# Three message-passing layers of a graph network over 400,000 edges

A Trainium2 kernel in raw Bass, and a series of changes to it. Each change is traced through the code, then its result is given.

A setup block loads weights, node features and edge data, clears the accumulators in DRAM, normalises the edge vectors into `rhat` and splits float32 tables into three bf16 parts. `edge_pass` then walks `NG` = 625 groups of 640 edges, five slots per turn, and `pipelined` runs each engine's steps with a lag in groups. The sync engine loads a slot, the tensor engine forms edge weights in PSUM, the vector engine multiplies and reduces them into messages, and the tensor engine sums messages with equal destination. In the scatter form ScalarE copies the sums out and GPSIMD adds them to the accumulators by indirect DMA. Semaphores that count finished groups order the engines, and `node_stage` turns the accumulators into the next layer's node table or, after layer 2, into `out`.

## The inputs

The reference program's inputs, by name, type and shape:

~~~text
x: float32 [12500, 16]
src: int32 [400000]
dst: int32 [400000]
edge_attr_16: float32 [400000, 16]
edge_attr_3: float32 [400000, 3]
edge_attr_48: float32 [400000, 48]
edge_type_90: int32 [400000]
L0_gnn_fc0_w1: float32 [48, 48]
L0_gnn_fc0_b1: float32 [48]
L0_gnn_fc0_w2: float32 [48, 320]
L0_gnn_fc0_b2: float32 [320]
L0_gnn_fc1_w1: float32 [48, 48]
L0_gnn_fc1_b1: float32 [48]
L0_gnn_fc1_w2: float32 [48, 320]
L0_gnn_fc1_b2: float32 [320]
L0_gnn_bn0_gs: float32 [16]
L0_gnn_bn0_bs: float32 [16]
L0_gnn_bn0_gv: float32 [4]
L0_gnn_bn1_gs: float32 [16]
L0_gnn_bn1_bs: float32 [16]
L1_gnn_Ws: float32 [16, 16]
L1_gnn_Wa: float32 [1, 48]
L1_gnn_weight: float32 [30, 16, 16]
L1_gnn_w_comp: float32 [90, 30]
~~~

## The kernel

This version passes the check below. Parts that the changes do not touch are left out, as marked.

~~~python
from contextlib import ExitStack
import concourse.bass as bass
from concourse import mybir
FP32 = mybir.dt.float32
BF16 = mybir.dt.bfloat16
U16 = mybir.dt.uint16
I32 = mybir.dt.int32
ALU = mybir.AluOpType
ACT = mybir.ActivationFunctionType
AX = mybir.AxisListType
P = 128
N = 12500
E = 400000
NT = E // P
G = 5
U = 5
GE = G * P
NG = NT // G
TURNS = NG // U
NS, NV = 16, 4
DE = 3 * NS
DH = 2 * DE
J = NS + NV
W = NS * J
R, NB = 90, 30
BLK = (N + P - 1) // P
NPAD = BLK * P
LAST = N - (BLK - 1) * P
ROWS = NPAD + P
F0, F1 = 32, 16
EPS = 1e-5
BATCHES = [(0, 2), (2, 5)]
BANK = 512
BATCH = 14
ROWS_AT = G * F0
def need(eng, sem, value):
    if isinstance(value, int) and value <= 0:
        return
    eng.wait_ge(sem, value)
def pipelined(eng, steps):
    peeled = 1 + any(lag for lag, _ in steps)
    def turn_of(it):
        for u in range(U):
            for lag, step in steps:
                turn, slot = it + (u - lag) // U, (u - lag) % U
                if isinstance(turn, int) and turn < 0:
                    continue
                step(turn, slot)
    for it in range(peeled):
        turn_of(it)
    with eng.Fori(peeled, TURNS) as it:
        turn_of(it)
    for u in range(max(lag for lag, _ in steps)):
        for lag, step in steps:
            if lag > u:
                step(TURNS + (u - lag) // U, (u - lag) % U)
def build(nc, x, eaT, he, ev, indices, dst_cols, dst_first, meta, w1, b1, w2, bn0, bn1, ws, wa, basis, comp, out):
    ctx = ExitStack()
    with ctx:
        def sb(name, shape, dt=FP32, on=ctx):
            return on.enter_context(nc.sbuf_tensor(name, shape, dt))
        def ps(name, shape, on=ctx):
            return on.enter_context(nc.psum_tensor(name, shape, FP32))
        def sem(name, on=ctx):
            return on.enter_context(nc.semaphore(name))
        def dram(name, shape, dt=FP32):
            return nc.dram_tensor(name, shape, dt, kind="Internal").ap()
# ... lines 68 to 84 left out
        diff_i = sb("diff_i", [P, P], I32)
        places_i = sb("places_i", [P, P], I32)
        places = sb("places", [P, P])
        eye = sb("eye", [F0, F0])
        mask = sb("mask", [P, BLK])
        node_i = sb("node_i", [P, BLK], I32)
        w1_sb = sb("w1_sb", [P, DH])
        b1_sb = sb("b1_sb", [DH, 1])
        w2_sb = sb("w2_sb", [P, 2, W])
        bn0_sb = sb("bn0_sb", [P, 2 * NS + NV])
        bn1_sb = sb("bn1_sb", [P, 2 * NS])
        ws_sb = sb("ws_sb", [NS, NS])
        wa_sb = sb("wa_sb", [NS, 3])
        wa_rep = sb("wa_rep", [NS, 3, P])
        u_all = sb("u_all", [P, 3, NS])
        rel_parts = sb("rel_parts", [P, 3, (NS + 1) * NS], BF16)
        rhat = sb("rhat", [P, NT, 3])
        x_sb = sb("x_sb", [P, BLK, NS])
        x1_sb = sb("x1_sb", [P, BLK, NS])
        inv_count = sb("inv_count", [P, BLK])
        first = sb("first", [P, NG], I32)
        minus_node = sb("minus_node", [P, NG])
        from_first = sb("from_first", [P, NT])
        dest_all = sb("dest_all", [P, NT], I32)
        outside = sb("outside", [P, 1], I32)
        def split_rows(chain, src, parts, rest):
            chain(nc.vector.tensor_copy(parts[:, :, 0, :], src))
            chain(nc.vector.tensor_tensor(rest[0], src, parts[:, :, 0, :], ALU.subtract))
# ... lines 113 to 115 left out
        with ExitStack() as st:
# ... lines 117 to 160 left out
            def _(sp):
                def load(dst, src):
                    sp.dma_start(dst, src).then_inc(loaded, 16)
                    n_loads[0] += 1
                for k in range(3):
                    sp.dma_start(long_sb[:, k, :], indices[k:k + 1, :].rearrange("a (p c) -> (a p) c", p=P)).then_inc(long_in, 16)
                sp.dma_start(ev_sb[:], ev).then_inc(ev_in, 16)
                load(w1_sb[:], w1)
                load(b1_sb[:], b1)
                load(w2_sb[:], w2)
                load(bn0_sb[:], bn0.partition_broadcast(P))
                load(bn1_sb[:], bn1.partition_broadcast(P))
                load(ws_sb[:], ws)
                load(wa_sb[:], wa)
                load(basis_sb[:], basis)
                load(comp_sb[:], comp)
                load(x_sb[:, 0:BLK - 1, :], x[0:(BLK - 1) * P, :].rearrange("(b p) f -> p b f", p=P))
                sp.wait_ge(zeroed, 2)
                load(x_sb[0:LAST, BLK - 1, :], x[(BLK - 1) * P:N, :])
                load(first[:], dst_first.partition_broadcast(P))
                load(dst_sb, dst_cols)
                sp.wait_ge(shortened, 1)
                for k in range(3):
                    sp.dma_start(short[k:k + 1, :].rearrange("a (p c) -> (a p) c", p=P), short_sb[:, k, :]).then_inc(short_out, 16)
                for a in acc0 + acc1 + acc2:
                    width = ROWS * a.shape[1] // P
                    sp.dma_start(a.rearrange("(p r) f -> p (r f)", p=P), zeros[:, 0:width]).then_inc(cleared, 16)
                sp.wait_ge(rel_copied, 1)
                sp.dma_start(rel_flat.rearrange("(i r o) -> r i o", i=NS, r=R),
                             rel_p[:].rearrange("r (i o) -> r i o", i=NS)).then_inc(rel_out, 16)
                sp.wait_ge(rel_out, 16)
                sp.dma_start(rel_io[:], rel_flat.rearrange("(r i o) -> r i o", r=R, i=NS)).then_inc(rel_in, 16)
                sp.wait_ge(loaded, 16 * n_loads[0])
                sp.dma_start(x_tab[0:NPAD, :].rearrange("(b p) f -> p b f", p=P), x_sb[:]).then_inc(x_out, 16)
                sp.dma_start(x_tab[NPAD:ROWS, :], zeros[:, 0:NS]).then_inc(x_out, 16)
                sp.dma_start(sv_tab[NPAD:ROWS, :], zeros[:, 0:F0]).then_inc(x_out, 16)
                sp.wait_ge(cleared, 16 * 3 * G)
                sp.wait_ge(split, 1)
                sp.dma_start(x_parts[0:NPAD, :].rearrange("(b p) f -> p b f", p=P),
                             x_split.rearrange("p b k f -> p b (k f)")).then_inc(x_out, 16)
                no_parts = zeros[:, 0:3 * F0 // 2].bitcast(BF16)
                sp.dma_start(x_parts[NPAD:ROWS, :], no_parts[:, 0:3 * NS]).then_inc(x_out, 16)
                sp.dma_start(sv_parts[NPAD:ROWS, :], no_parts).then_inc(x_out, 16)
                sp.wait_ge(short_out, 16 * 3)
                sp.wait_ge(x_out, 16 * 6)
            @block.gpsimd
            def _(pool):
                nc.gpsimd.iota(diff_i[:], pattern=[[1, P]], base=0, channel_multiplier=-1)
                nc.gpsimd.iota(places_i[:], pattern=[[1, P]], base=0, channel_multiplier=0)
                nc.gpsimd.iota(lane_i[:], pattern=[[0, 1]], base=0, channel_multiplier=1)
                nc.gpsimd.iota(spare_i[:], pattern=[[0, 1]], base=NPAD, channel_multiplier=1)
                nc.gpsimd.iota(node_i[:], pattern=[[P, BLK]], base=0, channel_multiplier=1).then_inc(iotas, 1)
            @block.vector
            def _(dve):
                done = [0]
                def chain(ins):
                    ins.then_inc(step, 1)
                    done[0] += 1
                    dve.wait_ge(step, done[0])
                nc.vector.memset(zeros[:], 0.0).then_inc(zeroed, 1)
                nc.vector.memset(x_sb[:, BLK - 1, :], 0.0).then_inc(zeroed, 1)
                nc.vector.memset(ones[:], 1.0)
                nc.vector.memset(rel_parts[:], 0.0)
                dve.wait_ge(iotas, 1)
                nc.vector.tensor_scalar(upper[:], diff_i[:], 0.0, None, ALU.is_ge)
                nc.vector.tensor_copy(lane[:], lane_i[:])
                nc.vector.tensor_copy(places[:], places_i[:])
                nc.vector.tensor_scalar(eye[:], diff_i[0:F0, 0:F0], 0.0, None, ALU.is_equal)
                dve.wait_ge(long_in, 16 * 3)
                nc.vector.tensor_copy(short_sb[:], long_sb).then_inc(shortened, 1)
                nc.vector.tensor_copy(spare[:], spare_i[:])
                nc.vector.tensor_scalar(mask[:], node_i[:], float(N), None, ALU.is_lt)
                dve.wait_ge(loaded, 16 * n_loads[0])
                nc.vector.tensor_copy(wa_rep[:], wa_sb[:, :].unsqueeze(2).broadcast_to([NS, 3, P])).then_inc(wa_ready, 1)
                split_rows(chain, x_sb[:], x_split, x_rest)
                nc.vector.drain().then_inc(split, 1)
                by_group = lambda a: a.rearrange("p (n g) -> p n g", g=G)
                chain(nc.vector.tensor_tensor(by_group(from_first[:]), by_group(dst_sb),
                                              first[:, :].unsqueeze(2).broadcast_to([P, NG, G]), ALU.subtract))
                nc.vector.tensor_scalar(minus_node[:], first[:], lane[:], -1.0, ALU.add, ALU.mult)
                chain(nc.vector.tensor_scalar(away[:], from_first[:], 0.0, None, ALU.is_lt))
                chain(nc.vector.reduce_sum(n_out[:, 0:1], away[:], AX.X))
                chain(nc.vector.tensor_scalar(away[:], from_first[:], float(P - 1), None, ALU.is_gt))
                chain(nc.vector.reduce_sum(n_out[:, 1:2], away[:], AX.X))
                nc.vector.tensor_tensor(n_out[:, 2:3], n_out[:, 0:1], n_out[:, 1:2], ALU.add).then_inc(counted, 1)
                dve.wait_ge(out_total, 1)
                nc.vector.tensor_copy(outside[:], ps_out[:])
                dve.wait_ge(ev_in, 16)
                chain(nc.vector.tensor_tensor(rhat[:], ev_sb[:], ev_sb[:], ALU.mult))
                nc.vector.reduce_sum(len2[:], rhat[:], AX.X).then_inc(squared, 1)
                dve.wait_ge(products, 1)
                nc.vector.tensor_copy(rel_p[:], ps_rel[:]).then_inc(rel_copied, 1)
                chain(nc.vector.tensor_copy(u_all[:], ps_u[:]))
                dve.wait_ge(rooted, 1)
                chain(nc.vector.tensor_scalar(inv, root, 1e-30, None, ALU.add))
                chain(nc.vector.reciprocal(inv, inv))
                chain(nc.vector.tensor_tensor(inv, inv, len2[:], ALU.mult))
                chain(nc.vector.tensor_tensor(root, root, inv, ALU.add))
                chain(nc.vector.tensor_scalar(root, root, 0.5, 1e-12, ALU.mult, ALU.add))
                chain(nc.vector.reciprocal(inv, root))
                nc.vector.tensor_tensor(rhat[:], ev_sb[:], inv.unsqueeze(2).broadcast_to([P, NT, 3]), ALU.mult)
                dve.wait_ge(rel_in, 16)
                nc.vector.tensor_copy(rel_oi[:, 1:, :], rel_io[:].rearrange("r i o -> r o i"))
                chain(nc.vector.tensor_copy(rel_oi[:, 0, :], u_all[0:R, 0, :]))
                flat = rel_oi[:].rearrange("r o i -> r (o i)")
                chain(nc.vector.tensor_copy(rel_parts[0:R, 0, :], flat))
                chain(nc.vector.tensor_tensor(rest[:, 0, :], flat, rel_parts[0:R, 0, :], ALU.subtract))
                chain(nc.vector.tensor_copy(rel_parts[0:R, 1, :], rest[:, 0, :]))
                chain(nc.vector.tensor_tensor(rest[:, 1, :], rest[:, 0, :], rel_parts[0:R, 1, :], ALU.subtract))
                chain(nc.vector.tensor_copy(rel_parts[0:R, 2, :], rest[:, 1, :]))
            @block.scalar
            def _(act):
                act.wait_ge(squared, 1)
                nc.scalar.activation(root, len2[:], ACT.Sqrt).then_inc(rooted, 1)
            @block.tensor
            def _(pe):
                pe.wait_ge(wa_ready, 1)
                nc.tensor.matmul(ps_rel[:], comp_sb[:], basis_sb[:], start=True, stop=True)
                for k in range(3):
                    mm = nc.tensor.matmul(ps_u[:, k, :], wa_rep[:, k, :], ws_sb[:], start=True, stop=True)
                mm.then_inc(products, 1)
                pe.wait_ge(counted, 1)
                nc.tensor.matmul(ps_out[:], ones[:], n_out[:, 2:3], start=True, stop=True).then_inc(out_total, 1)
        def pass_semaphores(layer, st):
            named = lambda what, layers=(0, 1, 2): sem(f"{what}_{layer}", st) if layer in layers else None
            in_ready = [named(f"in_ready{u}") for u in range(U)]
            rows_ready = [named(f"rows_ready{u}") for u in range(U)]
            hidden_out = [named(f"hidden_out{u}", (0,)) for u in range(U)]
            added = [named(f"added{g}") for g in range(G)]
            preset = named("preset")
            passed = named("passed")
            hid_mm = named("hid_mm", (0,))
            hid_ready = named("hid_ready", (0, 2))
            w_done = named("w_done")
            mult_done = named("mult_done")
            same_ready = named("same_ready")
            msg_ready = named("msg_ready")
            summed = named("summed")
            sums_taken = named("sums_taken")
            dest_ready = named("dest_ready")
            last_ready = named("last_ready", (0, 2))
            offset_ready = named("offset_ready", (0, 2))
            turned = named("turned", (1, 2))
            filled = named("filled", (1, 2))
            reduced = named("reduced", (0, 2))
            att_ready = named("att_ready", (2,))
            measured = named("measured", (0, 1))
            reads_ready = named("reads_ready", (0, 1))
            rows_mm = named("rows_mm", (0, 1))
            rows_taken = named("rows_taken", (0, 1))
            placed = named("placed", (2,))
            turned_up = named("turned_up", (2,))
            block_taken = named("block_taken", (2,))
            table_out = named("table_out", (2,))
            return (in_ready, rows_ready, hidden_out, added, preset, passed, hid_mm, hid_ready, w_done, mult_done,
                    same_ready, msg_ready, summed, sums_taken, dest_ready, last_ready, offset_ready, turned, filled,
                    reduced, att_ready, measured, reads_ready, rows_mm, rows_taken, placed, turned_up, block_taken, table_out)
        def edge_pass(layer, windowed, semaphores):
            (in_ready, rows_ready, hidden_out, added, preset, passed, hid_mm, hid_ready, w_done, mult_done,
             same_ready, msg_ready, summed, sums_taken, dest_ready, last_ready, offset_ready, turned, filled,
             reduced, att_ready, measured, reads_ready, rows_mm, rows_taken, placed, turned_up, block_taken, table_out) = semaphores
            conv = layer < 2
            gw = (NS, F0, NS)[layer]
# ... lines 324 to 333 left out
            with ExitStack() as st:
# ... lines 335 to 352 left out
                if by_window:
                    targets = sb(name("targets"), [P, U, GE], U16, on=st)
                    distance = sb(name("distance"), [P, GE], on=st)
                    reads = sb(name("reads"), [P, U, GE], BF16, on=st)
                    window = sb(name("window"), [P, U, 3, gw], BF16, on=st)
                if conv:
                    hid = sb(name("hid"), [P, U, GE], on=st)
                    turn_prod = sb(name("turn_prod"), [P, U, G, 3 * NV], on=st)
                else:
                    types = sb(name("types"), [P, U, GE], U16, on=st)
                    onehot = sb(name("onehot"), [P, U, GE], BF16, on=st)
                    he_sb = sb(name("he_sb"), [P, U, G, NS], on=st)
                    he_prod = sb(name("he_prod"), [P, U, G, NS], on=st)
                    edge = sb(name("edge"), [P, U, G], on=st)
                    att = sb(name("att"), [P, U, G], on=st)
                if layer == 0:
                    feat = sb(name("feat"), [P, U, GE], on=st)
                    ps_h = ps(name("ps_h"), [DH, 2, BANK], on=st)
                block = st.enter_context(nc.Block())
                dests = 2 if layer == 0 else 1
                loads = 3 + (layer == 2) + 2 * by_window - into_window
                @block.sync
                def _(sp):
                    def load(turn, u):
                        n = turn * U + u
                        if layer == 0:
                            need(sp, hid_mm, n - U + 1)
                        if layer == 1:
                            need(sp, w_done, 2 * (n - U + 1))
                            sp.sem_inc(passed)
                        if not conv:
                            need(sp, hid_ready, n - U + 1)
                            need(sp, turned, n - U + 1)
                        if by_window:
                            need(sp, rows_mm, n - U + 1)
                        if find_dests:
                            need(sp, offset_ready, n - U + 1)
                        elif not into_window:
                            need(sp, same_ready, n - U + 1)
                        sp.sem_inc(passed)
                        if not by_window:
                            need(sp, mult_done, 2 * (n - U + 1))
                            sp.sem_inc(passed)
                        e0 = n * GE
                        sp.dma_start(idx[:, u], meta[bass.ds(n, 1)].rearrange("a p k g -> (a p) k g")).then_inc(in_ready[u], 16)
                        if layer == 0:
                            sp.dma_start(feat[0:DE, u, :], eaT[:, bass.ds(e0, GE)]).then_inc(in_ready[u], 16)
                        elif layer == 1:
                            sp.dma_start(hid[0:DE, u, :], hidden1[:, bass.ds(e0, GE)]).then_inc(in_ready[u], 16)
                        else:
                            sp.dma_start(he_sb[:, u], he[bass.ds(n, 1)].rearrange("a p g f -> (a p) g f")).then_inc(in_ready[u], 16)
                            sp.dma_start(types[:, u, :], short[2:3, bass.ds(e0, GE)].partition_broadcast(P)).then_inc(in_ready[u], 16)
                        if by_window:
                            sp.dma_start(targets[:, u, :], short[1:2, bass.ds(e0, GE)].partition_broadcast(P)).then_inc(in_ready[u], 16)
                            base = sp.value_load(first[0:1, bass.ds(n, 1)], min_val=0, max_val=N - 1)
                            sp.dma_start(window[:, u].rearrange("p k f -> p (k f)"),
                                         (x_parts, sv_parts)[layer][bass.ds(base, P), :]).then_inc(in_ready[u], 16)
                        if not into_window:
                            sp.dma_start(keys[:, u, :], short[key:key + 1, bass.ds(e0, GE)].partition_broadcast(P)).then_inc(in_ready[u], 16)
                    def store_hidden(turn, u):
                        n = turn * U + u
                        need(sp, hid_ready, n + 1)
                        sp.sem_inc(passed)
                        sp.dma_start(hidden1[:, bass.ds(n * GE, GE)], hid[DE:DH, u, :]).then_inc(hidden_out[u], 16)
                    need(sp, preset, 1)
                    pipelined(sp, [(0, load)] + ([(2, store_hidden)] if layer == 0 else []))
                    if layer == 0:
                        for u in range(U):
                            sp.wait_ge(hidden_out[u], 16 * TURNS)
                    if into_window:
                        sp.wait_ge(block_taken, BLK // BATCH)
                        sp.dma_start(acc[0][0:NPAD, :].rearrange("(b p) f -> p b f", p=P), table_rows).then_inc(table_out, 16)
                        sp.wait_ge(table_out, 16)
                @block.gpsimd
                def _(pool):
                    def gather(turn, u):
                        n = turn * U + u
                        need(pool, in_ready[u], 16 * loads * (turn + 1))
                        need(pool, mult_done, 2 * (n - U + 1))
                        pool.sem_inc(passed)
                        for g in range(G):
                            nc.gpsimd.indirect_dma_start(
                                out=rows[:, u, g, :], out_offset=None, in_=table,
                                in_offset=bass.IndirectOffsetOnAxis(ap=idx[:, u, frm, g:g + 1], axis=0),
                            ).then_inc(rows_ready[u], 16)
                    def add(turn, u):
                        n = turn * U + u
                        need(pool, sums_taken, n + 1)
                        need(pool, dest_ready, (n + 1) * dests)
                        for g in range(G):
                            need(pool, added[g], 16 * n)
                            pool.sem_inc(passed)
                            nc.gpsimd.indirect_dma_start(
                                out=acc[g], out_offset=bass.IndirectOffsetOnAxis(ap=dest[:, u, g:g + 1], axis=0),
                                in_=sums[:, u, g, :], in_offset=None, compute_op=ALU.add,
                            ).then_inc(added[g], 16)
                    pipelined(pool, ([] if by_window else [(0, gather)]) + ([] if into_window else [(4, add)]))
                    if not into_window:
                        for g in range(G):
                            pool.wait_ge(added[g], 16 * NG)
                @block.tensor
                def _(pe):
                    def hidden(turn, u):
# ... lines 456 to 459 left out
                        for c in range(2):
                            mm = nc.tensor.matmul(ps_h[:, c, 0:GE // 2], w1_sb[:],
                                                  feat[:, u, c * (GE // 2):(c + 1) * (GE // 2)], start=True, stop=True)
                        mm.then_inc(hid_mm, 1)
                    def read_window(turn, u):
                        n = turn * U + u
# ... lines 466 to 469 left out
                        for g in range(G):
                            for k in range(3):
                                mm = nc.tensor.matmul(ps_sum[:, ROWS_AT + g * gw:ROWS_AT + (g + 1) * gw],
                                                      reads[:, u, g * P:(g + 1) * P], window[:, u, k, :], start=k == 0, stop=k == 2)
                        mm.then_inc(rows_mm, 1)
                    def weights(turn, u, g):
                        n = turn * U + u
# ... lines 477 to 528 left out
                def _(act):
                    def find_reads(turn, u):
                        n = turn * U + u
                        need(act, in_ready[u], 16 * loads * (turn + 1))
                        need(act, reads_ready, n)
                        nc.scalar.activation(distance[:], targets[:, u, :], ACT.Abs,
                                             bias=minus_node[:, bass.ds(n, 1)]).then_inc(measured, 1)
                        need(act, measured, n + 1)
                        need(act, rows_mm, n - U + 1)
                        nc.scalar.activation(reads[:, u, :], distance[:], ACT.Relu, bias=ones[:, 0:1],
                                             scale=-1.0).then_inc(reads_ready, 1)
                    def relu(turn, u):
                        n = turn * U + u
                        need(act, hid_mm, n + 1)
                        need(act, w_done, 2 * (n - U + 1))
                        need(act, hidden_out[u], 16 * turn)
                        nc.scalar.activation(hid[0:DH, u, :].rearrange("p (c e) -> p c e", c=2), ps_h[:, :, 0:GE // 2],
                                             ACT.Relu, bias=b1_sb[:]).then_inc(hid_ready, 1)
                    def take_rows(turn, u):
                        n = turn * U + u
                        need(act, rows_mm, n + 1)
                        need(act, summed, n - 2)
                        need(act, mult_done, 2 * (n - U + 1))
                        nc.scalar.activation(rows[:, u].rearrange("p g f -> p (g f)"), ps_sum[:, ROWS_AT:ROWS_AT + G * gw],
                                             ACT.Copy).then_inc(rows_taken, 1)
                    def take_sums(turn, u):
                        n = turn * U + u
                        need(act, summed, n + 1)
                        for g in range(G):
                            need(act, added[g], 16 * (n - U + 1))
                        nc.scalar.activation(sums[:, u].rearrange("p g f -> p (g f)"), ps_sum[:, 0:G * fw],
                                             ACT.Copy).then_inc(sums_taken, 1)
                        if find_dests:
                            need(act, offset_ready, n + 1)
                            nc.scalar.activation(dest[:, u, :], later[:, u, :], ACT.Identity, bias=spare[:]).then_inc(dest_ready, 1)
                        if layer == 0:
                            nc.scalar.activation(dest_all[:, bass.ds(n * G, G)], later[:, u, :], ACT.Identity,
                                                 bias=spare[:]).then_inc(dest_ready, 1)
                        if layer == 1:
                            nc.scalar.activation(dest[:, u, :], dest_all[:, bass.ds(n * G, G)], ACT.Copy).then_inc(dest_ready, 1)
                    need(act, preset, 1)
                    steps = ([(0, find_reads)] if by_window else []) + ([(1, relu)] if layer == 0 else [])
                    steps += ([(1, take_rows)] if by_window else []) + ([] if into_window else [(4, take_sums)])
                    if steps:
                        pipelined(act, steps)
                @block.vector
                def _(dve):
                    if conv:
                        nc.vector.memset(hid[0:DH, :, :], 0.0)
                        nc.vector.memset(hid[DH:P, :, :], 1.0)
                    if layer == 0:
                        nc.vector.memset(feat[:], 0.0)
                        nc.vector.memset(msg[:, :, :, J + 3 * NV:J + 3 * NV + 1], 1.0)
                        nc.vector.memset(msg[:, :, :, J + 3 * NV + 1:], 0.0)
                    if into_window:
                        nc.vector.memset(table_sb[:], 0.0)
                    nc.vector.drain().then_inc(preset, 1)
                    need(dve, preset, 1)
                    def find_same(turn, u):
                        n = turn * U + u
                        need(dve, in_ready[u], 16 * loads * (turn + 1))
                        need(dve, summed, n - U + 1)
                        if find_dests:
                            need(dve, dest_ready, (n - U + 1) * dests)
                            for g in range(G):
                                ins = nc.vector.scalar_tensor_tensor(
                                    out=same[:, u, g, :], in0=keys[:, u, g * P:(g + 1) * P], scalar=idx[:, u, to, g:g + 1],
                                    in1=upper[:], op0=ALU.is_equal, op1=ALU.mult, accum_out=later[:, u, g:g + 1])
                        else:
                            ins = nc.vector.tensor_tensor(same[:, u], keys[:, u, :].rearrange("p (g e) -> p g e", g=G),
                                                          idx[:, u, to, :].unsqueeze(2).broadcast_to([P, G, P]), ALU.is_equal)
                        ins.then_inc(same_ready, 1)
                    def find_last(turn, u):
                        n = turn * U + u
                        need(dve, same_ready, n + 1)
                        nc.vector.tensor_scalar(last[:, u, :], later[:, u, :], 1.0, None, ALU.is_equal).then_inc(last_ready, 1)
                    def find_offset(turn, u):
                        n = turn * U + u
                        need(dve, last_ready, n + 1)
                        nc.vector.scalar_tensor_tensor(out=later[:, u, :], in0=idx[:, u, to, :], scalar=spare[:], in1=last[:, u, :],
                                                       op0=ALU.subtract, op1=ALU.mult).then_inc(offset_ready, 1)
                    def find_place(turn, u):
                        n = turn * U + u
# ... lines 612 to 615 left out
                        ins.then_inc(same_ready, 1)
                    def place(turn, u):
                        n = turn * U + u
                        base = dve.value_load(first[0:1, bass.ds(n, 1)], min_val=0, max_val=N - 1)
                        part = table_sb[:, bass.ds(base, P)]
                        need(dve, placed, n)
                        need(dve, summed, n + 1)
                        nc.vector.tensor_tensor(part, ps_sum[0:fw, 0:P], part, ALU.add).then_inc(placed, 1)
                    def find_type(turn, u):
                        n = turn * U + u
                        need(dve, in_ready[u], 16 * loads * (turn + 1))
                        need(dve, w_done, 2 * (n - U + 1))
                        nc.vector.tensor_scalar(onehot[:, u, :], types[:, u, :], lane[:], None,
                                                ALU.is_equal).then_inc(hid_ready, 1)
                    def edge_products(turn, u):
                        nc.vector.tensor_tensor(he_prod[:, u], he_sb[:, u],
                                                u_all[:, 1:2, :].broadcast_to([P, G, NS]), ALU.mult).then_inc(turned, 1)
                    def edge_sums(turn, u):
                        need(dve, turned, turn * U + u + 1)
                        nc.vector.reduce_sum(edge[:, u, :], he_prod[:, u], AX.X).then_inc(filled, 1)
                    def rows_here(turn, u):
                        n = turn * U + u
                        if by_window:
                            need(dve, rows_taken, n + 1)
                        else:
                            need(dve, rows_ready[u], 16 * G * (turn + 1))
                    def directions(n):
                        return rhat[:, bass.ds(n * G, G), :].unsqueeze(2).broadcast_to([P, G, NV, 3])
                    def along_products(turn, u):
                        n = turn * U + u
                        rows_here(turn, u)
                        nc.vector.tensor_tensor(turn_prod[:, u].rearrange("p g (k c) -> p g k c", c=3),
                                                rows[:, u, :, J:F0].rearrange("p g (k c) -> p g k c", c=3),
                                                directions(n), ALU.mult).then_inc(turned, 1)
                    def along_sums(turn, u):
                        need(dve, turned, turn * U + u + 1)
                        nc.vector.reduce_sum(rows[:, u, :, NS:J], turn_prod[:, u].rearrange("p g (k c) -> p g k c", c=3),
                                             AX.X).then_inc(filled, 1)
                    def multiply(turn, u, b):
                        n = turn * U + u
# ... lines 656 to 661 left out
                        nc.vector.tensor_tensor(
# ... lines 663 to 665 left out
                            ALU.mult).then_inc(mult_done, 1)
                    def multiply_first(turn, u):
                        multiply(turn, u, 0)
                    def multiply_second(turn, u):
                        multiply(turn, u, 1)
                    def reduce(turn, u):
                        n = turn * U + u
                        need(dve, mult_done, 2 * (n + 1))
                        need(dve, summed, n - U + 1)
                        nc.vector.reduce_sum(msg[:, u, :, 0:nj], prod[:, u].rearrange("p g (j i) -> p g j i", i=ni),
                                             AX.X).then_inc(msg_ready if layer == 1 else reduced, 1)
                    def vectors(turn, u):
                        n = turn * U + u
                        need(dve, reduced, n + 1)
                        nc.vector.tensor_tensor(msg[:, u, :, J:J + 3 * NV].rearrange("p g (k c) -> p g k c", c=3),
                                                msg[:, u, :, 0:NV].unsqueeze(3).broadcast_to([P, G, NV, 3]),
                                                directions(n), ALU.mult).then_inc(msg_ready, 1)
                    def attention(turn, u):
                        n = turn * U + u
                        need(dve, reduced, n + 1)
                        need(dve, filled, n + 1)
                        nc.vector.tensor_tensor(att[:, u, :], msg[:, u, :, 0], edge[:, u, :], ALU.add).then_inc(att_ready, 1)
                    def attend(turn, u):
                        n = turn * U + u
                        need(dve, att_ready, n + 1)
                        nc.vector.tensor_tensor(msg[:, u, :, nj:], msg[:, u, :, 1:nj],
                                                att[:, u, :].unsqueeze(2).broadcast_to([P, G, NS]),
                                                ALU.mult).then_inc(msg_ready, 1)
                    if layer == 0:
                        pipelined(dve, [(0, find_same), (2, vectors), (0, multiply_first), (0, find_last), (0, multiply_second),
                                        (0, find_offset), (1, reduce)])
                    elif layer == 1:
                        pipelined(dve, [(0, along_products), (0, find_same), (0, along_sums), (1, reduce),
                                        (0, multiply_first), (0, multiply_second)])
                    else:
                        pipelined(dve, [(0, find_type), (0, edge_products)] + ([(0, find_place)] if into_window else [(0, find_same)])
                                  + [(0, edge_sums)] + ([(3, place)] if into_window else []) + [(2, attend), (0, multiply_first)]
                                  + ([] if into_window else [(0, find_last)]) + [(0, multiply_second)]
                                  + ([] if into_window else [(0, find_offset)]) + [(1, reduce), (1, attention)])
                    if into_window:
                        for k in range(BLK // BATCH):
                            need(dve, turned_up, k + 1)
                            nc.vector.tensor_copy(table_rows[:, k * BATCH:(k + 1) * BATCH, :].rearrange("p b f -> p (b f)"),
                                                  ps_w[:, k % G, 0:BATCH * F0]).then_inc(block_taken, 1)
        def node_stage(layer):
            fw = (F0, F1, F0)[layer]
            acc = (acc0, acc1, acc2)[layer]
            with ExitStack() as st:
# ... lines 714 to 740 left out
                def _(sp):
                    for g in range(G):
                        sp.dma_start(parts[:, g], acc[g][0:NPAD, :].rearrange("(b p) f -> p b f", p=P)).then_inc(in_ready, 16)
                    sp.wait_ge(finished, 1)
                    if layer == 0:
                        sp.dma_start(sv_tab[0:NPAD, :].rearrange("(b p) f -> p b f", p=P), y[:]).then_inc(stored, 16)
                        sp.dma_start(sv_parts[0:NPAD, :].rearrange("(b p) f -> p b f", p=P),
                                     sv_split.rearrange("p b k f -> p b (k f)")).then_inc(stored, 16)
                        sp.wait_ge(stored, 32)
                    elif layer == 1:
                        sp.dma_start(x1_tab.rearrange("(b p) f -> p b f", p=P), x1_sb[:]).then_inc(stored, 16)
                        sp.wait_ge(stored, 16)
                    else:
                        sp.dma_start(out[0:(BLK - 1) * P, :].rearrange("(b p) f -> p b f", p=P),
                                     y[:, 0:BLK - 1, 0:NS]).then_inc(stored, 16)
                        sp.dma_start(out[(BLK - 1) * P:N, :], y[0:LAST, BLK - 1, 0:NS]).then_inc(stored, 16)
                        sp.wait_ge(stored, 32)
                @block.tensor
                def _(pe):
                    for k in range(n_tot):
                        pe.wait_ge(partial, k + 1)
                        nc.tensor.matmul(ps_t[:, k, 0:F0], ones[:], row[:, 0, :], start=True, stop=True).then_inc(total, 1)
                @block.scalar
                def _(act):
                    for k, (square_of, root_of) in enumerate(rounds):
                        act.wait_ge(square, k + 1)
                        nc.scalar.activation(root_of, square_of, ACT.Sqrt).then_inc(rooted, 1)
# ... lines 768 to 770 left out
                    def chain(ins):
                        ins.then_inc(step, 1)
                        done[0] += 1
                        dve.wait_ge(step, done[0])
                    def over_nodes(part, k):
                        nc.vector.drain().then_inc(partial, 1)
                        dve.wait_ge(total, k + 1)
# ... lines 778 to 785 left out
                    def rows_of(a, n=None):
                        return a.unsqueeze(1).broadcast_to([P, BLK, a.shape[-1]])
# ... lines 788 to 861 left out
def kernel(x, src, dst, edge_attr_16, edge_attr_3, edge_attr_48, edge_type_90, L0_gnn_fc0_w1, L0_gnn_fc0_b1, L0_gnn_fc0_w2,
# ... lines 863 to 866 left out
    from concourse.bass_utils import run_bass_kernel_spmd as run
    def tiles(a):
        return a.reshape(NT, P, *a.shape[1:]).swapaxes(0, 1)
    def groups(a):
        return a.reshape(NG, G, P).transpose(0, 2, 1)
    def second(w, b, by_output):
        w = np.concatenate([w, np.zeros((DH - DE, W), np.float32), b[None], np.zeros((P - DH - 1, W), np.float32)], 0)
        wa, wb = w[:, :NS * NS].reshape(-1, NS, NS), w[:, NS * NS:]
        if by_output:
            wb = wb.reshape(-1, NS, NV)
            return np.concatenate([wb, wa], 2).transpose(0, 2, 1).reshape(-1, W)
        wb = wb.reshape(-1, NV, NS)
        return np.concatenate([wa, wb], 1).transpose(0, 2, 1).reshape(-1, W)
# ... lines 880 to 882 left out
    ins = {
        "x": x,
        "eaT": edge_attr_48.T,
        "he": edge_attr_16.reshape(NG, G, P, NS).transpose(0, 2, 1, 3),
        "ev": tiles(edge_attr_3),
        "indices": np.stack([src, dst, edge_type_90]),
        "dst_cols": tiles(dst),
        "dst_first": dst[None, ::GE],
        "meta": np.stack([groups(dst), groups(src)], 2),
        "w1": np.concatenate([np.concatenate([f(L0_gnn_fc0_w1), f(L0_gnn_fc1_w1)], 1), np.zeros((P - DE, DH), np.float32)], 0),
        "b1": np.concatenate([f(L0_gnn_fc0_b1), f(L0_gnn_fc1_b1)])[:, None],
        "w2": np.stack([second(f(L0_gnn_fc0_w2), f(L0_gnn_fc0_b2), True), second(f(L0_gnn_fc1_w2), f(L0_gnn_fc1_b2), False)], 1),
        "bn0": np.concatenate([f(L0_gnn_bn0_gs), f(L0_gnn_bn0_bs), f(L0_gnn_bn0_gv)])[None],
        "bn1": np.concatenate([f(L0_gnn_bn1_gs), f(L0_gnn_bn1_bs)])[None],
        "ws": f(L1_gnn_Ws),
        "wa": f(L1_gnn_Wa).reshape(3, NS).T,
# ... lines 899 to 903 left out
    args = {k: nc.dram_tensor(k, v.shape, mybir.dt.from_np(v.dtype), kind="ExternalInput").ap() for k, v in ins.items()}
    out = nc.dram_tensor("out", (N, NS), FP32, kind="ExternalOutput").ap()
# ... lines 906 to 908 left out
~~~

## The check

Each version is built for the chip and then run in the instruction-level simulator with its race detector on. The run must end, and the outputs must be finite and agree with the reference within bounds. A version can fail by a data race (a PSUM bank conflict among them), a semaphore race, a deadlock, NaN or inf, wrong values, a read of memory that it has not written, or a refusal by the build. The simulator fills memory that was never written with NaN and refuses most reads of bytes that still belong to an earlier tile.

## Change 1, to the kernel above

~~~diff
--- before.py
+++ after.py
@@ -88,16 +88,16 @@
         eye = sb("eye", [F0, F0])
         mask = sb("mask", [P, BLK])
         node_i = sb("node_i", [P, BLK], I32)
-        w1_sb = sb("w1_sb", [P, DH])
+        w1_sb = sb("w1_sb", [DH, DH])
         b1_sb = sb("b1_sb", [DH, 1])
-        w2_sb = sb("w2_sb", [P, 2, W])
+        w2_sb = sb("w2_sb", [DH + 1, 2, W])
         bn0_sb = sb("bn0_sb", [P, 2 * NS + NV])
         bn1_sb = sb("bn1_sb", [P, 2 * NS])
         ws_sb = sb("ws_sb", [NS, NS])
         wa_sb = sb("wa_sb", [NS, 3])
         wa_rep = sb("wa_rep", [NS, 3, P])
         u_all = sb("u_all", [P, 3, NS])
-        rel_parts = sb("rel_parts", [P, 3, (NS + 1) * NS], BF16)
+        rel_parts = sb("rel_parts", [R, 3, (NS + 1) * NS], BF16)
         rhat = sb("rhat", [P, NT, 3])
         x_sb = sb("x_sb", [P, BLK, NS])
         x1_sb = sb("x1_sb", [P, BLK, NS])
@@ -263,11 +263,11 @@
                 nc.vector.tensor_copy(rel_oi[:, 1:, :], rel_io[:].rearrange("r i o -> r o i"))
                 chain(nc.vector.tensor_copy(rel_oi[:, 0, :], u_all[0:R, 0, :]))
                 flat = rel_oi[:].rearrange("r o i -> r (o i)")
-                chain(nc.vector.tensor_copy(rel_parts[0:R, 0, :], flat))
-                chain(nc.vector.tensor_tensor(rest[:, 0, :], flat, rel_parts[0:R, 0, :], ALU.subtract))
-                chain(nc.vector.tensor_copy(rel_parts[0:R, 1, :], rest[:, 0, :]))
-                chain(nc.vector.tensor_tensor(rest[:, 1, :], rest[:, 0, :], rel_parts[0:R, 1, :], ALU.subtract))
-                chain(nc.vector.tensor_copy(rel_parts[0:R, 2, :], rest[:, 1, :]))
+                chain(nc.vector.tensor_copy(rel_parts[:, 0, :], flat))
+                chain(nc.vector.tensor_tensor(rest[:, 0, :], flat, rel_parts[:, 0, :], ALU.subtract))
+                chain(nc.vector.tensor_copy(rel_parts[:, 1, :], rest[:, 0, :]))
+                chain(nc.vector.tensor_tensor(rest[:, 1, :], rest[:, 0, :], rel_parts[:, 1, :], ALU.subtract))
+                chain(nc.vector.tensor_copy(rel_parts[:, 2, :], rest[:, 1, :]))
             @block.scalar
             def _(act):
                 act.wait_ge(squared, 1)
@@ -356,17 +356,17 @@
                     reads = sb(name("reads"), [P, U, GE], BF16, on=st)
                     window = sb(name("window"), [P, U, 3, gw], BF16, on=st)
                 if conv:
-                    hid = sb(name("hid"), [P, U, GE], on=st)
+                    hid = sb(name("hid"), [DH + 1, U, GE], on=st)
                     turn_prod = sb(name("turn_prod"), [P, U, G, 3 * NV], on=st)
                 else:
-                    types = sb(name("types"), [P, U, GE], U16, on=st)
-                    onehot = sb(name("onehot"), [P, U, GE], BF16, on=st)
+                    types = sb(name("types"), [R, U, GE], U16, on=st)
+                    onehot = sb(name("onehot"), [R, U, GE], BF16, on=st)
                     he_sb = sb(name("he_sb"), [P, U, G, NS], on=st)
                     he_prod = sb(name("he_prod"), [P, U, G, NS], on=st)
                     edge = sb(name("edge"), [P, U, G], on=st)
                     att = sb(name("att"), [P, U, G], on=st)
                 if layer == 0:
-                    feat = sb(name("feat"), [P, U, GE], on=st)
+                    feat = sb(name("feat"), [DH, U, GE], on=st)
                     ps_h = ps(name("ps_h"), [DH, 2, BANK], on=st)
                 block = st.enter_context(nc.Block())
                 dests = 2 if layer == 0 else 1
@@ -401,7 +401,7 @@
                             sp.dma_start(hid[0:DE, u, :], hidden1[:, bass.ds(e0, GE)]).then_inc(in_ready[u], 16)
                         else:
                             sp.dma_start(he_sb[:, u], he[bass.ds(n, 1)].rearrange("a p g f -> (a p) g f")).then_inc(in_ready[u], 16)
-                            sp.dma_start(types[:, u, :], short[2:3, bass.ds(e0, GE)].partition_broadcast(P)).then_inc(in_ready[u], 16)
+                            sp.dma_start(types[:, u, :], short[2:3, bass.ds(e0, GE)].partition_broadcast(R)).then_inc(in_ready[u], 16)
                         if by_window:
                             sp.dma_start(targets[:, u, :], short[1:2, bass.ds(e0, GE)].partition_broadcast(P)).then_inc(in_ready[u], 16)
                             base = sp.value_load(first[0:1, bass.ds(n, 1)], min_val=0, max_val=N - 1)
@@ -575,9 +575,9 @@
                 def _(dve):
                     if conv:
                         nc.vector.memset(hid[0:DH, :, :], 0.0)
-                        nc.vector.memset(hid[DH:P, :, :], 1.0)
+                        nc.vector.memset(hid[DH:DH + 1, :, :], 1.0)
                     if layer == 0:
-                        nc.vector.memset(feat[:], 0.0)
+                        nc.vector.memset(feat[0:DH, :, :], 0.0)
                         nc.vector.memset(msg[:, :, :, J + 3 * NV:J + 3 * NV + 1], 1.0)
                         nc.vector.memset(msg[:, :, :, J + 3 * NV + 1:], 0.0)
                     if into_window:
@@ -625,7 +625,7 @@
                         n = turn * U + u
                         need(dve, in_ready[u], 16 * loads * (turn + 1))
                         need(dve, w_done, 2 * (n - U + 1))
-                        nc.vector.tensor_scalar(onehot[:, u, :], types[:, u, :], lane[:], None,
+                        nc.vector.tensor_scalar(onehot[:, u, :], types[:, u, :], lane[0:R, :], None,
                                                 ALU.is_equal).then_inc(hid_ready, 1)
                     def edge_products(turn, u):
                         nc.vector.tensor_tensor(he_prod[:, u], he_sb[:, u],
@@ -870,7 +870,7 @@
     def groups(a):
         return a.reshape(NG, G, P).transpose(0, 2, 1)
     def second(w, b, by_output):
-        w = np.concatenate([w, np.zeros((DH - DE, W), np.float32), b[None], np.zeros((P - DH - 1, W), np.float32)], 0)
+        w = np.concatenate([w, np.zeros((DH - DE, W), np.float32), b[None]], 0)
         wa, wb = w[:, :NS * NS].reshape(-1, NS, NS), w[:, NS * NS:]
         if by_output:
             wb = wb.reshape(-1, NS, NV)
@@ -889,7 +889,7 @@
         "dst_cols": tiles(dst),
         "dst_first": dst[None, ::GE],
         "meta": np.stack([groups(dst), groups(src)], 2),
-        "w1": np.concatenate([np.concatenate([f(L0_gnn_fc0_w1), f(L0_gnn_fc1_w1)], 1), np.zeros((P - DE, DH), np.float32)], 0),
+        "w1": np.concatenate([np.concatenate([f(L0_gnn_fc0_w1), f(L0_gnn_fc1_w1)], 1), np.zeros((DH - DE, DH), np.float32)], 0),
         "b1": np.concatenate([f(L0_gnn_fc0_b1), f(L0_gnn_fc1_b1)])[:, None],
         "w2": np.stack([second(f(L0_gnn_fc0_w2), f(L0_gnn_fc0_b2), True), second(f(L0_gnn_fc1_w2), f(L0_gnn_fc1_b2), False)], 1),
         "bn0": np.concatenate([f(L0_gnn_bn0_gs), f(L0_gnn_bn0_bs), f(L0_gnn_bn0_gv)])[None],
~~~

The change cuts `w1_sb`, `w2_sb`, `rel_parts`, `hid`, `types`, `onehot` and `feat` to `DH`, `DH + 1` or `R` partitions, with matching slices, memsets and host arrays. Two things are to be checked: whether both operands of each matmul in `hidden` and `weights` span the same, fully written partitions, and whether the host's `w1` and `w2` have the row counts of `w1_sb` and `w2_sb`.

In `hidden` each matmul takes `w1_sb[:]` and a column slice of `feat[:, u, ...]`. Both tiles now have `DH` = 96 partitions. The load of `w1` writes all of the first. `nc.vector.memset(feat[0:DH, :, :], 0.0)` writes all of the second ahead of `preset`, and the DMA then refills rows 0 to 47. For `weights` the tiles shrink in pairs: `hid` and `w2_sb` to 97 partitions, `onehot` and `rel_parts` to 90. The memsets of `hid` cover rows 0 to 95 and row 96. `find_type` writes all 90 rows of `onehot` from `types`, which is broadcast to `R`, and the three copies fill `rel_parts`. Each pair has equal height, and no row left in it is unwritten.

On the host, `w1` stacks 48 weight rows and `DH - DE` = 48 zero rows, 96 in all, the height of `w1_sb`. `second` stacks 48, 48 and the one bias row, 97 in all, the height of `w2_sb`. The 31 rows dropped there were zeros, so no term of the sum is lost.

Verdict: it passes the check.

Result: the version passed the check.

## Change 2, to the kernel above

~~~diff
--- before.py
+++ after.py
@@ -574,8 +574,8 @@
                 @block.vector
                 def _(dve):
                     if conv:
-                        nc.vector.memset(hid[0:DH, :, :], 0.0)
-                        nc.vector.memset(hid[DH:P, :, :], 1.0)
+                        nc.vector.memset(hid[:], 0.0)
+                        nc.vector.memset(hid[DH:DH + 1, :, :], 1.0)
                     if layer == 0:
                         nc.vector.memset(feat[:], 0.0)
                         nc.vector.memset(msg[:, :, :, J + 3 * NV:J + 3 * NV + 1], 1.0)
~~~

The change sets all of `hid` to 0.0 and then row `DH` alone to 1.0, in place of two memsets over disjoint partitions. Two things are to be checked: whether the memset of `hid[DH:DH + 1, :, :]` is ordered after the memset of `hid[:]` that covers the same row, and whether the rows of `hid` above `DH`, now 0.0, meet only zero rows of `w2_sb`.

`nc.vector.memset(hid[:], 0.0)` writes partitions 0 to 127. The next line, `nc.vector.memset(hid[DH:DH + 1, :, :], 1.0)`, writes all `U * GE` = 3,200 columns of partition 96 a second time. Neither memset carries a `then_inc`, and no `wait_ge` stands between them. The only increment nearby, `nc.vector.drain().then_inc(preset, 1)`, follows both, so it orders later readers and not this pair. Two writes of one row are therefore separated by queue position alone, and the race detector meets an unsynchronised write after write on `hid` in layer 0.

The Trainium skill, on the page "VectorE: DVE Perf Modes", models a Vector instruction whose output starts in another quadrant than the last output as held until all earlier ones finish. Partition 96 against partition 0 is such a case, so by that model the chip keeps the order and only the check's rule is broken.

Rows 97 to 127 of `hid` now hold 0.0, and the host gives `w2` 31 zero rows there, so the products are zero. The first place decides.

Verdict: it fails with a data race.

Result: the version failed with a data race.

~~~text
RaceCondition: Single-core race (core 0)
WRITE(hid_0w) without proper synchronization with prior op WRITE(hid_0w) which is DVE instruction #44, but this WRITE is only synchronized with DVE instructions through #43.
Prior Instruction I-2283 : DVE Memset out=[dt.float32@hid_0w_set:[[3200, 128], [1, 3200]]] mode=Const constant=0 
Current Instruction I-2284 : DVE Memset out=[dt.float32@hid_0w_set+307200:[[3200, 1], [1, 3200]]] mode=Const constant=1065353216 
~~~

## Change 3, to the kernel above

~~~diff
--- before.py
+++ after.py
@@ -575,9 +575,9 @@
                 def _(dve):
                     if conv:
                         nc.vector.memset(hid[0:DH, :, :], 0.0)
-                        nc.vector.memset(hid[DH:P, :, :], 1.0)
+                        nc.vector.memset(hid[DH:DH + 1, :, :], 1.0)
                     if layer == 0:
-                        nc.vector.memset(feat[:], 0.0)
+                        nc.vector.memset(feat[0:DH, :, :], 0.0)
                         nc.vector.memset(msg[:, :, :, J + 3 * NV:J + 3 * NV + 1], 1.0)
                         nc.vector.memset(msg[:, :, :, J + 3 * NV + 1:], 0.0)
                     if into_window:
~~~

The change narrows the memset of ones in `hid` to row `DH` and the zero memset of `feat` to rows `0:DH`, leaving both tiles at `P` partitions. Two things are to be checked: whether every partition of `feat` that the matmuls in `hidden` read has been written, and whether every partition of `hid` that `weights` reads has been written.

`feat` is still declared `[P, U, GE]`, 128 partitions. Its writers are now `nc.vector.memset(feat[0:DH, :, :], 0.0)`, rows 0 to 95, and the DMA into `feat[0:DE, u, :]`, rows 0 to 47. The matmul in `hidden` takes `feat[:, u, c * (GE // 2):(c + 1) * (GE // 2)]` against `w1_sb[:]`, which also has 128 partitions. It therefore reads rows 96 to 127, which nothing writes. `feat` is allocated on the pass's own stack, after the setup's stack has closed, so those rows hold NaN fill or the bytes of an earlier tile, and the check admits neither. The zero rows of `w1_sb` do not excuse the read.

`hid` also keeps `P` partitions, while its memsets now reach only rows 0 to 96, so rows 97 to 127 have lost their writer as well. That fault is met later. In layer 0 `relu` fills `hid` only behind `need(act, hid_mm, n + 1)`, and `hid_mm` is raised by the matmul that reads `feat`. The read of `feat` for group 0 stops the version.

Verdict: it reads memory that it has not written, or goes out of bounds.

Result: the version read memory that it had not written, or went out of bounds.

~~~text
RuntimeError: Attempt to read data for sbuf tensor feat_0w (id: 65) accessed memory that's potentially conflicting with
  - work (line 61, 
~~~

## Change 4, on top of change 1

~~~diff
--- before.py
+++ after.py
@@ -220,7 +220,6 @@
                 nc.vector.memset(zeros[:], 0.0).then_inc(zeroed, 1)
                 nc.vector.memset(x_sb[:, BLK - 1, :], 0.0).then_inc(zeroed, 1)
                 nc.vector.memset(ones[:], 1.0)
-                nc.vector.memset(rel_parts[:], 0.0)
                 dve.wait_ge(iotas, 1)
                 nc.vector.tensor_scalar(upper[:], diff_i[:], 0.0, None, ALU.is_ge)
                 nc.vector.tensor_copy(lane[:], lane_i[:])
@@ -289,8 +288,8 @@
             added = [named(f"added{g}") for g in range(G)]
             preset = named("preset")
             passed = named("passed")
-            hid_mm = named("hid_mm", (0,))
-            hid_ready = named("hid_ready", (0, 2))
+            hid_mm = named("hid_mm")
+            hid_ready = named("hid_ready")
             w_done = named("w_done")
             mult_done = named("mult_done")
             same_ready = named("same_ready")
~~~

The change removes the memset of `rel_parts`, now `R` partitions tall, and allocates `hid_mm` and `hid_ready` in every layer. Two things are to be checked: whether the three chained copies write every element of `rel_parts` before anything reads it, and whether no layer that gains `hid_mm` or `hid_ready` waits on it for an increment that nothing makes.

`rel_parts` is declared `[R, 3, (NS + 1) * NS]`, which is 90 partitions of three parts of 272 columns. The chained copies have the outputs `rel_parts[:, 0, :]`, `rel_parts[:, 1, :]` and `rel_parts[:, 2, :]`, so they cover every element. Within setup the subtractions read parts 0 and 1, each after `chain` has waited for the copy that wrote it. The memset's zeros were wholly overwritten, and it raised no semaphore that anything counts.

`hid_mm` is new in layers 1 and 2, `hid_ready` in layer 1. The printed waits on `hid_mm` are in `load`, under `if layer == 0:`, and in `relu`, a step of layer 0 only. Those on `hid_ready` are in `load`, under `if not conv:`, where `find_type` raises it, and in `store_hidden`, a step of layer 0 only. In the version it starts from, these names were `None` in the layers concerned, and `need` with a positive value would have called `wait_ge` on `None`, so no unguarded wait stood there to be armed, and where the printed steps put a wait under an `if`, the test is of the layer or the form, not of the semaphore. The passes' semaphores grow from 103 to 106, of the 256 on the core, of which some are reserved.

Verdict: it passes the check.

Result: the version passed the check.

## Change 5, on top of change 1

~~~diff
--- before.py
+++ after.py
@@ -220,7 +220,6 @@
                 nc.vector.memset(zeros[:], 0.0).then_inc(zeroed, 1)
                 nc.vector.memset(x_sb[:, BLK - 1, :], 0.0).then_inc(zeroed, 1)
                 nc.vector.memset(ones[:], 1.0)
-                nc.vector.memset(rel_parts[:], 0.0)
                 dve.wait_ge(iotas, 1)
                 nc.vector.tensor_scalar(upper[:], diff_i[:], 0.0, None, ALU.is_ge)
                 nc.vector.tensor_copy(lane[:], lane_i[:])
~~~

The change removes the memset of `rel_parts`, which is now declared with `R` partitions. Two things are to be checked: whether the chained copies into `rel_parts[:, 0, :]`, `rel_parts[:, 1, :]` and `rel_parts[:, 2, :]` together write every element of the tile, and whether every matmul of `weights` that reads `rel_parts` stays within those `R` partitions and runs after the copies.

The tile is `[R, 3, (NS + 1) * NS]`, 90 partitions of three parts of 272 columns. The outputs of the three chained copies are `rel_parts[:, 0, :]`, `rel_parts[:, 1, :]` and `rel_parts[:, 2, :]`: 3 times 272 columns on all 90 partitions, so no element is left to the memset. The subtractions that read parts 0 and 1 come after `chain` has waited for the copy of that part.

No line of `weights` is in the diff, so its reads name the same partitions of the same 90-row tile as in the version it starts from. The order is untouched as well. The last copy is chained, so the vector engine passes `dve.wait_ge(step, done[0])` only once that copy is done. It then reaches the pass, where `nc.vector.drain().then_inc(preset, 1)` releases `load`, and `find_type` fills `onehot` only after those loads. The memset stood ahead of the copies and carried no `then_inc`. `zeroed` still reaches 2 from the memsets of `zeros` and `x_sb`.

Verdict: it passes the check.

Result: the version passed the check.

## Change 6, on top of change 5

~~~diff
--- before.py
+++ after.py
@@ -437,7 +437,7 @@
                     def add(turn, u):
                         n = turn * U + u
                         need(pool, sums_taken, n + 1)
-                        need(pool, dest_ready, (n + 1) * dests)
+                        need(pool, dest_ready, n + 1)
                         for g in range(G):
                             need(pool, added[g], 16 * n)
                             pool.sem_inc(passed)
~~~

The change makes `add` wait for `dest_ready` at `n + 1` in place of `(n + 1) * dests`. Two things are to be checked: whether in layer 0, where `take_sums` raises `dest_ready` twice per group, the new count orders `add` after the write of `dest[:, u, :]` for group `n`, and whether elsewhere `n + 1` equals the increments made once that write is done.

In layer 0 `take_sums` issues three activations per group in this order: the copy into `sums`, raising `sums_taken`; the write of `dest[:, u, :]`, raising `dest_ready`; the write of `dest_all`, raising `dest_ready` again. The write of `dest` for group n is thus increment 2n + 1 of `dest_ready`. For group 0 that is increment 1, and a wait for 1 covers it. For group 1 it is increment 3, but `add` now waits for 2, which the `dest_all` write of group 0 supplies.

The other waits do not close the gap. `sums_taken` reaches 2 at group 1's copy into `sums`, which ScalarE issues ahead of its write of `dest`. `need(pool, added[g], 16 * n)` asks for 16, the scatter of group 0. GPSIMD can therefore use `dest[:, 1, 0:1]` as scatter offsets while ScalarE has yet to write slot 1: a data race on `dest`, and on a chip rows added at wrong places.

Elsewhere `dests` is 1. Layer 1 raises `dest_ready` once per group, after writing `dest`, and layer 2's scatter form does the same, so there n + 1 is the right count. Layer 0 decides.

Verdict: it fails with a data race.

Result: the version failed with a data race.

~~~text
RaceCondition: Single-core race (core 0)
READ(dest_0w) without proper synchronization with prior op WRITE(dest_0w) which is Activation instruction #28, but this READ is only synchronized with Activation instructions through #27.
Prior Instruction I-1894 : ACT Activation wait:S[offset_ready_0]>=2 out=[dt.int32@dest_0w_set+5:[[25, 128], [1, 5]]] in=[dt.float32@later_0w_set+5:[[25, 128], [1, 5]], dt.float32@spare_set:[[1, 128], [1, 1]], 1, 0] func=ActivationFunctionType.Identity  update:S[dest_ready_0]++1
[cut]
~~~
